# A change to a kernel

A Trainium2 kernel in raw Bass. Each change is traced through the code before it is run; then its result is given, and at the end why.

## The inputs

From the reference program:

~~~python
kernel_name = 'mk_pixart_seq_d1_seqx_r8_99ff40'
~~~

The reference program's inputs, by name, type and shape:

~~~text
x: float32 [8, 256, 128]
cond_1024: float32 [8, 128]
ctx_768: float32 [8, 1601, 96]
L0_xcond_ln1_w: float32 [128]
L0_xcond_ln1_b: float32 [128]
L0_xcond_g1_w: float32 [128, 128]
L0_xcond_g1_b: float32 [128]
L0_xcond_b1_w: float32 [128, 128]
L0_xcond_b1_b: float32 [128]
L0_xcond_ln2_w: float32 [128]
L0_xcond_ln2_b: float32 [128]
L0_xcond_g2_w: float32 [128, 128]
L0_xcond_g2_b: float32 [128]
L0_xcond_b2_w: float32 [128, 128]
L0_xcond_b2_b: float32 [128]
L0_xcond_sa_wq: float32 [128, 1024]
L0_xcond_sa_wkv: float32 [128, 2048]
L0_xcond_sa_wo: float32 [1024, 128]
L0_xcond_sa_bo: float32 [128]
L0_xcond_ca_lnc_w: float32 [96]
L0_xcond_ca_lnc_b: float32 [96]
L0_xcond_ca_wq: float32 [128, 1024]
L0_xcond_ca_wkv: float32 [96, 2048]
L0_xcond_ca_wo: float32 [1024, 128]
L0_xcond_ca_bo: float32 [128]
L0_xcond_ff_w1: float32 [128, 512]
L0_xcond_ff_b1: float32 [512]
L0_xcond_ff_w2: float32 [512, 128]
L0_xcond_ff_b2: float32 [128]
~~~

## The kernel

This version passes the check below. Parts that the changes do not touch are left out, as marked.

~~~python
from contextlib import ExitStack
import concourse.bass as bass
import numpy as np
from concourse import mybir
F32 = mybir.dt.float32
F32R = mybir.dt.float32r
ALU = mybir.AluOpType
ACT = mybir.ActivationFunctionType
AX = mybir.AxisListType
D = 128
DH = 64
PAIR = 2 * DH
N = 256
W = 2 * N
EPS = 1e-5
SCALE = DH ** -0.5
UNROLL = 4
GROUP = 4
SLOTS = 4
class Stage:
    def __init__(self, name, pe, dve, act, pool, sp, xuses=("m", "sum", "o")):
        self.name = name
        orders = [[self.word(w) for w in text.split()] for text in (pe, dve, act, pool, sp)]
        self.pe, self.dve, self.act, self.pool, self.sp = orders
        self.lead = max(by for order in orders for _, _, by in order)
        self.lag = -min(by for order in orders for _, _, by in order)
        self.xuses = [w for w in self.pe if w[0] in xuses]
    @staticmethod
    def word(text):
        what, by = text.split("+") if "+" in text else (text, "0")
        name = what.rstrip("0123456789")
        return name, int("0" + what[len(name):]), int(by)
class Cross(Stage):
    def __init__(self, name, rows, keys, tile, chunk, pe, dve, act, pool, sp):
        super().__init__(name, pe, dve, act, pool, sp, ("q", "v", "m", "sum", "o"))
        self.rows, self.keys, self.tile = rows, keys, tile
        self.tiles = [(a, min(tile, keys - a)) for a in range(0, keys, tile)]
        self.units = [list(range(a, min(a + 2, len(self.tiles)))) for a in range(0, len(self.tiles), 2)]
        cuts = list(range(0, keys, chunk))
        self.chunks = [(a, b - a) for a, b in zip(cuts, cuts[1:] + [keys])]
        self.vgroups = [list(range(a, min(a + 4, len(self.tiles)))) for a in range(0, len(self.tiles), 4)]
        self.width = keys + keys % 2
    def unit_of(self, key):
        return (key - 1) // (2 * self.tile)
# ... lines 45 to 68 stand in the diff
                  "a0+1 s6+-1 p4+-1 v2 a1+1 s0 sum+-1 p5+-1 p6+-1 s1 a2+1 k3+1 p0 o+-1 s2",
                  "ka0+1 am5 kt1+1 kl0+1 kc1+1 am6 nm kt2+1 ka1+1 kc2+1 am0+1 ka2+1 kl1+1 am1+1 rc+-1 "
                  "dv+-1 am2+1 kt3+1 kl2+1 ad+-1 kc3+1 am3+1 ka3+1 kt0+2 am4+1 kc0+2 qt+2 qc+2 kl3+1",
                  "e3+-1 e4+-1 ve0 kh0+1 e5+-1 ve1 qh+1 mr kh1+1 e6+-1 ve2 e0 oe+-1 kh2+1 e1 e2 kh3+1 "
# ... lines 73 to 79 stand in the diff
        def sem(name):
# ... lines 81 to 87 stand in the diff
        mod = sb("mod", [D, 4, B])
        epsc = sb("epsc", [D, 1])
        meanw = sb("meanw", [D, D])
        onesw = sb("onesw", [D, DH])
        ident = sb("ident", [D, D])
        rope = sb("rope", [PAIR, 2 * M])
        ropeq = sb("ropeq", [PAIR, 2 * N])
        kv_w = [sb(f"kv_w{i}", [D, 2 * PAIR]) for i in range(UNROLL)]
# ... lines 96 to 102 stand in the diff
        qrotb = [sb(f"qrot{i}", [PAIR, N]) for i in range(2)]
        KH, KL = ([sb(f"{name}{i}", [PAIR, CROSS.width], F32R) for i in range(2)] for name in ("KH", "KL"))
        QH, QL = ([sb(f"{name}{i}", [PAIR, N], F32R) for i in range(UNROLL)] for name in ("QH", "QL"))
# ... lines 106 to 109 left out
        PR = [sb(f"P{i}", [D, 2, W]) for i in range(4)]
        psum_acc = sb("psum_acc", [D, 2, W])
# ... lines 112 to 114 left out
        oraw = sb("oraw", [PAIR, N])
# ... lines 116 to 136 stand in the diff
        s_ada_mm = sem("adaln_products")
# ... lines 138 to 145 left out
        class LayerNorm:
            def __init__(self, name):
                self.mean = sem(name + "_mean")
                self.centred = sem(name + "_centred")
                self.squared = sem(name + "_squared")
                self.var = sem(name + "_var")
                self.std = sem(name + "_std")
                self.inv = sem(name + "_inverse")
# ... lines 154 to 159 stand in the diff
                self.w = [sem(f"{n}_weights_loaded{i}") for i in range(UNROLL)]
                self.wo = sem(n + "_wo_loaded")
                self.qk = sem(n + "_projected")
# ... lines 163 to 184 left out
        class CrossSteps:
            def __init__(self, a):
# ... lines 187 to 215 left out
                self.oe = sem(n + "_o_read")
                self.sum = sem(n + "_sum")
                self.inv = sem(n + "_sum_inverse")
# ... lines 219 to 225 stand in the diff
                body(j)
# ... lines 227 to 230 left out
        def wait(eng, semaphore, value):
            if value > 0:
# ... lines 233 to 247 stand in the diff
            wait(eng, x.s, times(J, NU) - 2 * NU + a_.unit_of(sum(a_.chunks[c])) + 1)
        def q_free(eng, J):
            wait(eng, x.s, times(J, NU) - (UNROLL - 1) * NU)
# ... lines 251 to 264 left out
        def halves(tile):
# ... lines 266 to 290 stand in the diff
            for dst, source in ((cols, cols_in), (condT, cT_in), (ada, ada_in), (xT, xT_in),
                                (ropeq, rope_in[:, 2 * M:]), (ident, ident_in)):
                sp.dma_start(dst[:], source).then_inc(s_const, 16)
            def self_weights(J, _):
                r = J % UNROLL
                kv, wq, _ = packs["sa"]
# ... lines 297 to 312 stand in the diff
            def cross_weights(J, pair):
                r = J % UNROLL
                kv, wq, _ = packs["ca"]
                wait(sp, x.vp, times(J, NV) - (UNROLL - 1) * NV)
                sp.dma_start(kv_w[r][0:DC, :], kv[pair]).then_inc(x.w[r], 16)
                sp.dma_start(q_w[r][:, :], wq[pair]).then_inc(x.w[r], 16)
# ... lines 319 to 327 left out
            def swap_k(J, c):
                w = a_.chunks[c][1]
                wait(sp, x.kt, times(J, NK) + c + 1)
                for k in range(2):
                    sp.dma_start(swapped[c][k::2, 0:w], turned[c][1 - k::2, 0:w]).then_inc(x.kswap[c], 16)
            def cross_weights_of(J, _):
# ... lines 334 to 344 stand in the diff
            for c in range(NLN):
                sp.wait_ge(s_y, c + 1)
                sp.dma_start(outT[:, c * LNC:(c + 1) * LNC], xT[:, c * LNC:(c + 1) * LNC]
                             ).then_inc(s_out, 16)
            sp.wait_ge(s_out, 16 * NLN)
        @block.gpsimd
        def _(pool):
# ... lines 352 to 368 stand in the diff
                    pool.tensor_tensor(low(J, 0, 0, W), QK[J % 2][:, :], high(J, 0, 0, W).bitcast(F32), ALU.subtract
                                       ).then_inc(z.l, 1)
                def fold(J, _):
                    P = PR[J % 4]
# ... lines 373 to 379 stand in the diff
                    wait(pool, x.qc, times(J, 1) + 1)
# ... lines 381 to 403 left out
                def fold(J, _):
                    wait(pool, x.acc, times(J, NU) + NU - 1)
                    rows = a_.tile
# ... lines 407 to 452 stand in the diff
                    wait(act, z.s, J - UNROLL + 1)
                    copy(high(J, 0, 0, W), QK[J % 2][:, :]).then_inc(z.h, 1)
                def read_v(J, _):
# ... lines 456 to 462 left out
                def exponentials(J, _):
# ... lines 464 to 466 left out
                    act.activation(PR[J % 4][:, :, :], SP[:, :, :], ACT.Exp, scale=SCALE).then_inc(z.e, 1)
                def read_o(J, _):
# ... lines 469 to 475 stand in the diff
                    wait(act, x.qa, times(J, 1) + 1)
                    q_free(act, J)
                    copy(QH[J % UNROLL][:, :], qrotb[J % 2][:, :]).then_inc(x.qh, 1)
# ... lines 479 to 501 left out
                def read_o(J, _):
# ... lines 503 to 520 stand in the diff
                wait(act, s_f, n - 1)
# ... lines 522 to 524 left out
        def _(dve):
            def adaln_vectors():
                dve.wait_ge(s_ada_mm, 1)
                n = 0
                for i in range(2):
# ... lines 530 to 535 left out
                    dve.tensor_scalar(mod[:, 2 * i, :], modt[:, 2 * i, :], cols[:, 4 * i:4 * i + 1], None,
                                      ALU.mult).then_inc(s_mod, 1)
                    dve.scalar_tensor_tensor(out=mod[:, 2 * i + 1, :], in0=modt[:, 2 * i, :],
# ... lines 539 to 568 stand in the diff
            def self_attention():
                def turn(J, _):
# ... lines 571 to 600 left out
                def add(J, _):
                    if J % PAIRS == PAIRS - 1:
# ... lines 603 to 609 stand in the diff
                def turn_q(J, _):
# ... lines 611 to 664 left out
                def divide(J, _):
# ... lines 666 to 668 left out
                    dve.tensor_tensor(oT[:, :], oraw[:, :], XB[:, 0:N], ALU.mult).then_inc(x.ot, 1)
                def add(J, _):
                    wait(dve, x.y, times(J, 1) + 1)
# ... lines 672 to 693 stand in the diff
                dve.tensor_tensor(xT[:, c * LNC:(c + 1) * LNC], xT[:, c * LNC:(c + 1) * LNC],
# ... lines 695 to 727 stand in the diff
                while j >= -a.lead:
# ... lines 729 to 737 left out
            def self_attention():
# ... lines 739 to 779 left out
                def scores(J, _):
# ... lines 781 to 783 left out
                    for t in range(2):
# ... lines 785 to 787 left out
                        for n, (keys, queries) in enumerate(terms):
                            for h in range(2):
# ... lines 790 to 797 stand in the diff
                        for h in range(2):
                            ins = pe.matmul(OB[half(h), 0:N], VS(J)[:, t, half(h)],
# ... lines 800 to 807 left out
                def output(J, _):
                    if J % PAIRS == PAIRS - 1:
                        wait(pe, z.wo, 16 * PAIRS)
                        wait(pe, z.ot, J + 1)
                        x_free(SELF, readers, J, ("o", 0))
                        for p in range(PAIRS):
                            for h in range(2):
                                ins = pe.matmul(XB[half(h), 0:N], o_w[p][:, half(h)], oTs[p][:, :],
# ... lines 816 to 823 stand in the diff
                           "o": (x.added, lambda K, k: K + 1)}
                def loaded(J):
# ... lines 826 to 831 stand in the diff
                                        ainT[:, batch(J) * N:batch(J) * N + N], start=True, stop=True)
                    ins.then_inc(x.qp, 1)
                def project_k(J, c):
                    lo, w = a_.chunks[c]
                    at = batch(J) * M + lo
                    loaded(J)
# ... lines 838 to 844 stand in the diff
                    x_free(a_, readers, J, ("v", g))
                    for k, t in enumerate(a_.vgroups[g]):
# ... lines 847 to 853 stand in the diff
                    (lo, w), last = a_.chunks[u // 2], u == NM - 1
                    w += w % 2
                    wait(pe, x.kh, times(J, NK) + u // 2 + 1)
# ... lines 857 to 909 left out
                def output(J, _):
                    r = J % UNROLL
                    wait(pe, x.wo[r], J // UNROLL * 16 + 16)
                    wait(pe, x.ot, times(J, 1) + 1)
                    x_free(a_, readers, J, ("o", 0))
# ... lines 915 to 942 stand in the diff
                pe.wait_ge(LN3.done, c + 1)
# ... lines 944 to 956 left out
def kernel(**inputs):
    import concourse.bacc as bacc
    from concourse.bass_utils import run_bass_kernel_spmd
# ... lines 960 to 965 stand in the diff
    def packs(p):
        wk, wv = np.split(a[p + "_wkv"], 2, axis=1)
        return np.concatenate([by_pair(wk), by_pair(wv)], axis=2), by_pair(a[p + "_wq"]), \
            a[p + "_wo"].reshape(pairs, PAIR, D_)
    inv = np.float32(1) / (10000.0 ** (np.arange(0, DH, 2) / DH)).astype(np.float32)
    ang = np.arange(M, dtype=np.float32)[:, None] * inv[None, :]
    cos, sin = np.cos(ang).T, np.sin(ang).T
    C = np.tile(np.repeat(cos, 2, axis=0), (2, 1))
    Sg = np.tile(np.stack([sin, -sin], axis=1).reshape(DH, M), (2, 1))
    rope = np.concatenate([C, Sg, C[:, :n], Sg[:, :n]], axis=1)
    ff = a["ff_w1"].shape[1] // D_
    cols = np.stack([a["ln1_w"], a["ln1_b"], a["g1_b"], a["b1_b"], a["ln2_w"], a["ln2_b"], a["g2_b"],
                     a["b2_b"], a["sa_bo"], a["ca_bo"], a["ff_b2"], a["ff_b2"]]
                    + list(a["ff_b1"].reshape(ff, D_)), axis=1)
# ... lines 980 to 986 stand in the diff
        "w1": a["ff_w1"],
# ... lines 988 to 994 left out
    arrays = {k: np.ascontiguousarray(v) for k, v in arrays.items()}
# ... lines 996 to 1002 stand in the diff
    return r.results[0]["outT_dram"].reshape(D_, B, n).transpose(1, 2, 0)
~~~

## The check

Each version is built for the chip and then run in the instruction-level simulator with its race detector on. The run must end, and the outputs must be finite and agree with the reference within bounds. A version can fail by a data race, a semaphore race, a deadlock, NaN or inf, wrong values, a read of memory that it has not written, or a refusal by the build. The simulator fills memory that was never written with NaN and refuses most reads of bytes that still belong to an earlier tile.

## Change 1, to the kernel above

~~~diff
--- before.py
+++ after.py
@@ -45,24 +45,28 @@
     def chunk_of(self, c):
         last = self.tiles[self.units[c][-1]]
         return max(k for k, (a, _) in enumerate(self.chunks) if a < sum(last))
-def block_kernel(nc, xT_in, cT_in, ctxT_in, cols_in, cols96_in, ada_in, packs, w1_in, w2_in,
+def block_kernel(nc, xT_in, cT_in, ctx_in, cols_in, cols96_in, ada_in, packs, w1_in, w2_in,
                  rope_in, ident_in, outT):
     T = xT_in.shape[1]
     B = T // N
-    M = ctxT_in.shape[1] // B
-    DC = ctxT_in.shape[0]
+    M = rope_in.shape[1] // 2 - N
+    DC = cols96_in.shape[0]
+    CT = -(-M // D)
+    CW = CT * DC
+    TAIL = M - (CT - 1) * D
+    CG = -(-CT // 4)
     PAIRS = packs["sa"][0].shape[0]
     STEPS = B * PAIRS
     FF = w1_in.shape[1] // D
     LNC = 512
     NLN = T // LNC
-    CLN = 402
-    NCL = 32
+    CTX = B * M + 56
+    TOK = CTX - B * CW
     SELF = Stage("sa",
-                 "qk+3 sum+-1 p+-1 s v+2 a+2 m+1 o+-1",
-                 "r+2 am+1 t+3 rc+-1 dv+-1 c+3 ad+-1",
-                 "ve+1 mr h+2 oe+-1 e",
-                 "l+2 f",
+                 "qk+3 v+2 sum+-1 p+-1 s a+2 ct m+1 o+-1",
+                 "r+2 am+1 t+3 rc+-1 dv+-1 c+3 ad+-1 cn",
+                 "e mr+1 ca cn ve+3 h+3 oe",
+                 "l+2 cp f cq",
                  "w+3 x+2")
     CROSS = Cross("ca", DC, M, 124, 512,
                   "a3 k0+1 v3+-1 p1+-1 a4 s3+-1 q+1 p2+-1 a5 s4+-1 v0 k1+1 s5+-1 a6 v1 k2+1 p3+-1 m "
@@ -73,7 +77,8 @@
                   "ve3",
                   "c2+-1 c3+-1 qa+1 c4+-1 c5+-1 cf+-1 c6+-1 c1 ql+1",
                   "w+2 k3 k0+1 q+1 k1+1 wo k2+1")
-    assert B == PAIRS == 2 * UNROLL and LNC == 2 * N and NCL * CLN >= B * M
+    assert B == PAIRS == 2 * UNROLL and LNC == 2 * N and T == GROUP * LNC
+    assert all(B * M - b * (M - CW) >= 0 and (M - CW) * b + (512 - 4 * DC) * 3 <= TOK for b in range(B))
     with ExitStack() as ctx:
         def sb(name, shape, dt=F32):
             return ctx.enter_context(nc.sbuf_tensor(name, shape, dt))
@@ -81,7 +86,7 @@
             return ctx.enter_context(nc.semaphore(name))
         xT = sb("xT", [D, T])
         ainT = sb("ainT", [D, T])
-        ctxT_all = sb("ctxT_all", [DC, NCL * CLN])
+        ctxT_all = sb("ctxT_all", [D, CTX])
         cols = sb("cols", [D, cols_in.shape[1]])
         cols96 = sb("cols96", [DC, 2])
         condT = sb("condT", [D, B])
@@ -96,7 +101,6 @@
         q_w = [sb(f"q_w{i}", [D, PAIR]) for i in range(UNROLL)]
         o_w = [sb(f"o_w{i}", [PAIR, D]) for i in range(PAIRS)]
         select = sb("select", [D, GROUP, D])
-        meanw96 = sb("meanw96", [DC, DC])
         turned, swapped = ([sb(f"{name}{i}", [PAIR, W]) for i in range(SLOTS)]
                            for name in ("turned", "swapped"))
         QK = [sb(f"QK{i}", [PAIR, W]) for i in range(2)]
@@ -116,21 +120,24 @@
         oT = sb("oT", [PAIR, N])
         oraws = [sb(f"oraws{i}", [PAIR, N]) for i in range(2)]
         oTs = [sb(f"oTs{i}", [PAIR, N]) for i in range(PAIRS)]
+        csq = [rope[:, i * CW:(i + 1) * CW].rearrange("p (t c) -> p t c", c=DC) for i in range(2)]
+        ctree = sb("ctree", [D, 2 * CT, DC // 2])
+        cmean, cstd = sb("cmean", [D, B * CT]), sb("cstd", [D, B * CT])
         S = [ctx.enter_context(nc.psum_tensor(f"S{i}", [D, 2, W], F32)) for i in range(2)]
         PB = [ctx.enter_context(nc.psum_tensor(f"PB{i}", [D, 512], F32)) for i in range(3)]
         OB = ctx.enter_context(nc.psum_tensor("OB", [D, 512], F32))
         SP, MP, KB, XB = S[0], S[1], PB[0:2], PB[2]
         def vpart(i, k):
             return Vb[i][:, 4 * k:4 * k + 4, :].rearrange("p a b -> p (a b)")
-        xc = [PR[0][:, 0], PR[0][:, 1], PR[1][:, 0], PR[1][:, 1],
-              psum_acc[:, 0], psum_acc[:, 1], PR[2][:, 0], PR[2][:, 1]]
+        xc = [PR[0][:, 0], PR[0][:, 1], PR[1][:, 0], PR[1][:, 1]]
         sq, sd, rstd = [vpart(0, 0), vpart(0, 1)], vpart(1, 0), vpart(1, 1)
         w1_sb, w2_sb = vpart(0, 2), vpart(1, 2)
         hidden_sb = [psum_acc[:, 0], psum_acc[:, 1]]
         ada = vpart(0, 2)
         modt = vpart(1, 2)[:, 0:4 * B].rearrange("p (k b) -> p k b", b=B)
         s_const = sem("constants_loaded")
-        s_ctx = sem("context_loaded")
+        s_cols = sem("context_columns_loaded")
+        s_rope = sem("rotations_loaded")
         s_set = sem("constants_set")
         s_rows = sem("stack_rows_set")
         s_sel = sem("selectors_set")
@@ -154,6 +161,18 @@
                 self.cast = sem(name + "_broadcast")
                 self.unit = sem(name + "_unit")
                 self.done = sem(name + "_done")
+        class ContextNorm:
+            def __init__(self):
+                self.load = [sem(f"ctx_loaded{b}") for b in range(B)]
+                self.tree = sem("ctx_tree")
+                self.mean = sem("ctx_mean")
+                self.centred = sem("ctx_centred")
+                self.squared = sem("ctx_squared")
+                self.std = sem("ctx_std")
+                self.inv = sem("ctx_inverse")
+                self.unit = sem("ctx_unit")
+                self.turned = sem("ctx_transposed")
+                self.done = sem("ctx_done")
         class SelfSteps:
             def __init__(self, a):
                 n = a.name
@@ -219,7 +238,8 @@
                 self.ot = sem(n + "_o_scaled")
                 self.y = sem(n + "_y")
                 self.added = sem(n + "_added")
-        LN1, LNX, LN2, LN3 = LayerNorm("ln1"), LayerNorm("lnx"), LayerNorm("ln2"), LayerNorm("ln3")
+        LN1, LN2, LN3 = LayerNorm("ln1"), LayerNorm("ln2"), LayerNorm("ln3")
+        cx = ContextNorm()
         x, z = CrossSteps(CROSS), SelfSteps(SELF)
         def run_steps(a, body):
             for j in range(-a.lead, STEPS + a.lag):
@@ -233,15 +253,13 @@
                 eng.wait_ge(semaphore, value)
         def half(h):
             return slice(h * DH, (h + 1) * DH)
-        def context(c):
-            return ctxT_all[:, bass.ds(c * CLN, CLN)]
         a_ = CROSS
         NU, NK, NV = len(a_.units), len(a_.chunks), len(a_.vgroups)
         NM = 2 * NK - 1
-        def in_order(order, do):
+        def in_order(order, do, ahead=()):
             def body(j):
                 for what, k, by in order:
-                    if 0 <= j + by < STEPS:
+                    if 0 <= j + by < STEPS and (what, k, j + by) not in ahead:
                         do[what](j + by, k)
             return body
         def k_free(eng, J, c):
@@ -266,25 +284,26 @@
             return tile.rearrange("p (a n) -> p a n", n=N)
         def rows_of(c):
             return a_.tiles[a_.units[c][0]][1], len(a_.units[c]) * N
-        def run_groups(eng, count, order, run):
-            words = [(w.rstrip("0123456789"), int("0" + w.lstrip("abcdefghijklmnopqrstuvwxyzABCDEFGHIJKLMNOPQRSTUVWXYZ")))
-                     for w in order.split()]
-            def body(g, r, new, old):
-                for what, k in words:
-                    if what.islower() and new:
-                        run(what, g, k, r)
-                    if what.isupper() and old:
-                        run(what.lower(), g - 1, k, 1 - r)
-            body(0, 0, True, False)
-            if count > 2:
-                body(1, 1, True, True)
-                body(2, 0, True, True)
-                with eng.Fori(1, count // 2 - 1) as i:
-                    body(2 * i + 1, 1, True, True)
-                    body(2 * i + 2, 0, True, True)
-            if count > 1:
-                body(count - 1, (count - 1) % 2, True, True)
-            body(count, count % 2, False, True)
+        def run_words(order, *tables):
+            for text in order.split():
+                what, k, _ = Stage.word(text)
+                [table[what] for table in tables if what in table][0](k)
+        def first(do, *words):
+            return {w: (lambda k, w=w: do[w](0, k)) for w in words}
+        def tokens(b):
+            return ctxT_all[:, TOK + b * CW:TOK + (b + 1) * CW].rearrange("p (t c) -> p t c", c=DC)
+        def over(stat, lo, hi):
+            return stat[:, lo:hi].rearrange("p (t a) -> p t a", a=1).broadcast_to([D, hi - lo, DC])
+        ROPE = 44
+        SQUARES = {0: 0, 1: 1, 4: 2, 5: 3, 19: 4, 20: 5, 31: 6, 32: 7}
+        ROOTS = {12: 0, 39: 1}
+        INVERSES = {13: 0, 40: 1}
+        TURNS = {J: n for n, J in enumerate(list(range(24, 40)) + list(range(45, 61)))}
+        BLOCKS = [("sum", 0), ("sum", 1), ("var", 0), ("var", 1), ("sum", 2), ("sum", 3), ("var", 2), ("var", 3)]
+        def tree_end(what, g, upto=8):
+            return 8 * BLOCKS.index((what, g)) + upto
+        def turns_before(J):
+            return len([j for j in TURNS if j < J])
         block = ctx.enter_context(nc.Block())
         @block.sync
         def _(sp):
@@ -297,16 +316,20 @@
                 wait(sp, z.v, J - UNROLL + 1)
                 sp.dma_start(kv_w[r][:, :], kv[J % PAIRS]).then_inc(z.w[r], 16)
                 sp.dma_start(q_w[r][:, :], wq[J % PAIRS]).then_inc(z.w[r], 16)
+                for b in ((0, 1), (2, 3), (4,), (5,), (6,), (7,))[J] if J < 6 else ():
+                    sp.dma_start(ctxT_all[:, TOK + b * CW:TOK + (b + 1) * CW], ctx_in[:, b * CW:(b + 1) * CW]
+                                 ).then_inc(cx.load[b], 16)
             def self_swap(J, _):
                 i = J % SLOTS
                 wait(sp, z.t, J + 1)
                 for k in range(2):
                     sp.dma_start(swapped[i][k::2, :], turned[i][1 - k::2, :]).then_inc(z.swap[i], 16)
-                if J < B:
-                    sp.dma_start(ctxT_all[:, J * M:(J + 1) * M], ctxT_in[:, J * M:(J + 1) * M]).then_inc(s_ctx, 16)
                 if J == B:
-                    sp.dma_start(cols96[:], cols96_in).then_inc(s_ctx, 16)
-                    sp.dma_start(rope[:], rope_in[:, 0:2 * M]).then_inc(s_ctx, 16)
+                    sp.dma_start(cols96[:], cols96_in).then_inc(s_cols, 16)
+                if ROPE <= J < ROPE + 4:
+                    lo, hi = ((J - ROPE + i) * M // 2 for i in range(2))
+                    sp.wait_ge(cx.tree, tree_end("var", B // 2 - 1, 2))
+                    sp.dma_start(rope[:, lo:hi], rope_in[:, lo:hi]).then_inc(s_rope, 16)
             for pair in range(PAIRS):
                 sp.dma_start(o_w[pair][:, :], packs["sa"][2][pair]).then_inc(z.wo, 16)
             run_steps(SELF, in_order(SELF.sp, {"w": self_weights, "x": self_swap}))
@@ -334,11 +357,15 @@
                 cross_weights(J, J % PAIRS)
             def cross_out_weights_of(J, _):
                 cross_out_weights(J, J % PAIRS)
+            sp.wait_ge(z.v, STEPS)
+            for J in range(2):
+                cross_weights(J, J)
+            for c in range(2):
+                swap_k(0, c)
             sp.wait_ge(z.added, B)
-            sp.wait_ge(LN2.done, NLN)
-            sp.wait_ge(LNX.done, NCL)
             run_steps(a_, in_order(a_.sp, {"q": swap_q, "k": swap_k, "w": cross_weights_of,
-                                              "wo": cross_out_weights_of}))
+                                              "wo": cross_out_weights_of},
+                                   [("w", 0, 0), ("w", 0, 1), ("k", 0, 0), ("k", 1, 0)]))
             sp.wait_ge(x.pv, NU * STEPS)
             sp.dma_start(w1_sb, w1_in).then_inc(s_w1, 16)
             sp.dma_start(w2_sb, w2_in).then_inc(s_w1, 16)
@@ -352,17 +379,82 @@
             pool.memset(meanw[:], 1.0 / D).then_inc(s_set, 1)
             pool.memset(onesw[:], 1.0).then_inc(s_set, 1)
             pool.memset(epsc[:], EPS).then_inc(s_set, 1)
-            pool.memset(ctxT_all[:, B * M:NCL * CLN], 0.0).then_inc(s_set, 1)
             pool.memset(select[:], 0.0).then_inc(s_sel, 1)
-            pool.memset(meanw96[:, :], 1.0 / DC).then_inc(s_sel, 1)
-            pool.wait_ge(s_sel, 2)
+            pool.wait_ge(s_sel, 1)
             for k in range(GROUP):
                 pool.memset(select[32 * k:32 * k + 1, k], 1.0).then_inc(s_sel, 1)
-                pool.wait_ge(s_sel, k + 3)
+                pool.wait_ge(s_sel, k + 2)
             for i in range(2):
                 pool.memset(KH[i][:, CROSS.keys:CROSS.width].bitcast(F32), 0.0).then_inc(s_rows, 1)
             pool.memset(share[:, :].bitcast(F32), 1.0 / DH).then_inc(s_rows, 1)
+            def tree(what, g, piece):
+                at = tree_end(what, g, 0)
+                out = (cmean if what == "sum" else cstd)[:, 2 * g * CT:2 * (g + 1) * CT].rearrange(
+                    "p (t a) -> p t a", a=1)
+                if piece < 2:
+                    b = 2 * g + piece
+                    wait(pool, cx.tree, at)
+                    if what == "sum":
+                        pool.wait_ge(cx.load[b], 16)
+                        source = tokens(b)
+                    else:
+                        wait(pool, cx.squared, b + 1)
+                        source = csq[piece][:, :, :]
+                    half = DC // 2
+                    pool.tensor_tensor(ctree[:, piece * CT:(piece + 1) * CT, :], source[:, :, 0:half],
+                                       source[:, :, half:DC], ALU.add).then_inc(cx.tree, 1)
+                for n, (levels, w) in enumerate((((2,), (24,)), ((3,), (12,)), ((4, 5), (6, 3)))):
+                    if piece == n + 2:
+                        for level, w in zip(levels, w):
+                            pool.wait_ge(cx.tree, at + level)
+                            pool.tensor_tensor(ctree[:, :, 0:w], ctree[:, :, 0:w], ctree[:, :, w:2 * w], ALU.add
+                                               ).then_inc(cx.tree, 1)
+                if piece == 5:
+                    pool.wait_ge(cx.tree, at + 6)
+                    pool.tensor_tensor(out, ctree[:, :, 0:1], ctree[:, :, 1:2], ALU.add).then_inc(cx.tree, 1)
+                    pool.wait_ge(cx.tree, at + 7)
+                    pool.tensor_tensor(out, out, ctree[:, :, 2:3], ALU.add).then_inc(cx.tree, 1)
+                    if what == "sum":
+                        pool.wait_ge(cx.tree, at + 8)
+                        cols_g = slice(2 * g * CT, 2 * (g + 1) * CT)
+                        pool.tensor_scalar(cmean[:, cols_g], cmean[:, cols_g], 1.0 / DC, None, ALU.mult
+                                           ).then_inc(cx.mean, 1)
+            def quarter(g, piece):
+                b, cuts = 2 * g + piece // 2, (0, (CT + 1) // 2, CT)
+                return b, cuts[piece % 2], cuts[piece % 2 + 1]
+            def centre_context(g, piece):
+                b, lo, hi = quarter(g, piece)
+                part = tokens(b)[:, lo:hi, :]
+                pool.wait_ge(cx.mean, g + 1)
+                pool.tensor_tensor(part, part, over(cmean, b * CT + lo, b * CT + hi), ALU.subtract
+                                   ).then_inc(cx.centred, 1)
+            def scale_context(g, piece):
+                b, lo, hi = quarter(g, piece)
+                part = tokens(b)[:, lo:hi, :]
+                pool.wait_ge(cx.inv, g // 2 + 1)
+                pool.wait_ge(cx.squared, b + 1)
+                pool.tensor_tensor(part, part, over(cstd, b * CT + lo, b * CT + hi), ALU.mult).then_inc(cx.unit, 1)
+            def pieces(what, g):
+                return [(what, g, piece) for piece in range(6 if what in ("sum", "var") else 4)]
+            def context_piece(what, g, piece):
+                if what == "centre":
+                    centre_context(g, piece)
+                elif what == "scale":
+                    scale_context(g, piece)
+                else:
+                    tree(what, g, piece)
             def self_attention():
+                agenda = [p for block in (("var", 0), ("var", 1), ("sum", 2), ("centre", 2), ("scale", 0), ("scale", 1),
+                                          ("sum", 3), ("centre", 3), ("var", 2), ("var", 3)) for p in pieces(*block)]
+                agenda += [None] * 7 + pieces("scale", 2) + pieces("scale", 3)
+                def context_first(J, _):
+                    n = (J - 3) // 2 * 3 + (J - 3) % 2 * 2
+                    if 0 <= n < len(agenda) and agenda[n]:
+                        context_piece(*agenda[n])
+                def context_second(J, _):
+                    n = (J - 3) // 2 * 3 + 1
+                    if (J - 3) % 2 == 0 and 0 <= n < len(agenda) and agenda[n]:
+                        context_piece(*agenda[n])
                 def low_parts(J, _):
                     wait(pool, z.h, J + 1)
                     wait(pool, z.s, J - UNROLL + 1)
@@ -373,7 +465,8 @@
                     wait(pool, z.e, J + 1)
                     wait(pool, z.sum, J - 1)
                     pool.tensor_tensor(added_up(J), P[:, :, 0:N], P[:, :, N:2 * N], ALU.add).then_inc(z.f, 1)
-                run_steps(SELF, in_order(SELF.pool, {"l": low_parts, "f": fold}))
+                run_steps(SELF, in_order(SELF.pool, {"l": low_parts, "f": fold, "cp": context_first,
+                                                     "cq": context_second}))
             def cross():
                 def rotate_q(J, _):
                     i = J % 2
@@ -407,46 +500,32 @@
                     pool.tensor_tensor(psum_acc[0:rows, :, 0:N], psum_acc[0:rows, :, 0:N],
                                        psum_acc[0:rows, :, N:2 * N], ALU.add).then_inc(x.fold, 1)
                 run_steps(a_, in_order(a_.pool, {"qa": rotate_q, "ql": low_q, "c": accumulate, "cf": fold}))
+            for block_ in (("sum", 0), ("centre", 0), ("sum", 1), ("centre", 1)):
+                for p in pieces(*block_):
+                    context_piece(*p)
             self_attention()
             cross()
         @block.scalar
         def _(act):
             def copy(out, in_):
                 return act.activation(out, in_, ACT.Copy)
-            def norm(ln, groups, rows, width, output):
-                def square(c, k):
+            def norm(ln, i, order, *others):
+                def square(c):
                     wait(act, ln.centred, c + 1)
                     wait(act, ln.var, c - 1)
-                    act.activation(sq[k % 2][0:rows, 0:width], xc[k][0:rows, 0:width], ACT.Square
-                                   ).then_inc(ln.squared, 1)
-                def root(g, r):
-                    wait(act, ln.var, (g + 1) * GROUP)
-                    wait(act, ln.inv, g)
-                    act.activation(sd[:, 0:width], (PB[2], OB)[r][:, 0:width], ACT.Sqrt, bias=epsc[:, :]
-                                   ).then_inc(ln.std, 1)
-                def affine(c, k):
+                    act.activation(sq[c % 2][:, :], xc[c][:, :], ACT.Square).then_inc(ln.squared, 1)
+                def root(_):
+                    wait(act, ln.var, GROUP)
+                    act.activation(sd[:, :], XB[:, :], ACT.Sqrt, bias=epsc[:, :]).then_inc(ln.std, 1)
+                def affine(c):
                     wait(act, ln.unit, c + 1)
-                    output(c, xc[k][0:rows, 0:width]).then_inc(ln.done, 1)
-                def run(what, g, k, r):
-                    if what == "square":
-                        square(g * GROUP + k, r * GROUP + k)
-                    if what == "root":
-                        root(g, r)
-                    if what == "out":
-                        affine(g * GROUP + k, r * GROUP + k)
-                run_groups(act, groups, "square0 square1 square2 OUT0 square3 OUT1 OUT2 OUT3 root", run)
-            def adaln(ln, i):
-                def output(c, unit):
                     for h in range(2):
                         b = 2 * c + h
-                        ins = act.activation(ainT[:, b * N:(b + 1) * N], unit[:, h * N:(h + 1) * N],
+                        ins = act.activation(ainT[:, b * N:(b + 1) * N], xc[c][:, h * N:(h + 1) * N],
                                              ACT.Identity, scale=mod[:, 2 * i, b:b + 1],
                                              bias=mod[:, 2 * i + 1, b:b + 1])
-                    return ins
-                norm(ln, NLN // GROUP, D, LNC, output)
-            def context_out(c, unit):
-                return act.activation(context(c), unit, ACT.Identity, scale=cols96[:, 0:1],
-                                      bias=cols96[:, 1:2])
+                    ins.then_inc(ln.done, 1)
+                run_words(order, {"square": square, "root": root, "out": affine}, *others)
             def self_attention():
                 def high_parts(J, _):
                     wait(act, z.r, J + 1)
@@ -469,7 +548,30 @@
                     wait(act, z.pv, J + 1)
                     wait(act, z.ot, J - 1)
                     copy(oraws[J % 2][:, :], OB[:, 0:N]).then_inc(z.oe, 1)
-                run_steps(SELF, in_order(SELF.act, {"h": high_parts, "ve": read_v, "mr": rows_of_max,
+                def context_squares(J, _):
+                    if J in SQUARES:
+                        b = SQUARES[J]
+                        g = b // 2
+                        wait(act, cx.centred, 2 * b + 2)
+                        if g > 0:
+                            wait(act, cx.tree, tree_end("var", g - 1, b % 2 + 1))
+                        act.activation(csq[b % 2][:, :, :], tokens(b), ACT.Square).then_inc(cx.squared, 1)
+                    if J in ROOTS:
+                        g = 2 * ROOTS[J]
+                        columns = slice(g * 2 * CT, (g + 2) * 2 * CT)
+                        wait(act, cx.tree, tree_end("var", g + 1))
+                        act.activation(cstd[:, columns], cstd[:, columns], ACT.Sqrt, bias=epsc[:, :], scale=1.0 / DC
+                                       ).then_inc(cx.std, 1)
+                def context_out(J, _):
+                    if J in TURNS:
+                        b, g = TURNS[J] // CG, TURNS[J] % CG
+                        at, w = b * M + 4 * g * D, min(4 * D, M - 4 * g * D)
+                        if TURNS[J] == 0:
+                            act.wait_ge(s_cols, 16)
+                        wait(act, cx.turned, TURNS[J] + 1)
+                        act.activation(ctxT_all[0:DC, at:at + w], OB[0:DC, 0:w], ACT.Identity,
+                                       scale=cols96[:, 0:1], bias=cols96[:, 1:2]).then_inc(cx.done, 1)
+                run_steps(SELF, in_order(SELF.act, {"cn": context_squares, "ca": context_out, "h": high_parts, "ve": read_v, "mr": rows_of_max,
                                                     "e": exponentials, "oe": read_o}))
             def cross():
                 def high_q(J, _):
@@ -503,18 +605,17 @@
                     wait(act, x.pv, times(J, NU) + NU)
                     wait(act, x.ot, times(J, 1))
                     copy(oraw[:, :], OB[:, 0:N]).then_inc(x.oe, 1)
-                run_steps(a_, in_order(a_.act, {"qh": high_q, "kh": high_k, "ve": read_v,
-                                                       "mr": rows_of_max, "e": exponentials, "oe": read_o}))
-            act.wait_ge(s_set, 4)
+                do = {"qh": high_q, "kh": high_k, "ve": read_v, "mr": rows_of_max, "e": exponentials, "oe": read_o}
+                norm(LN2, 0, "square0 square1 square2 square3 root kh0 kh1 out0 out1 out2 out3", first(do, "kh"))
+                run_steps(a_, in_order(a_.act, do, [("kh", 0, 0), ("kh", 1, 0)]))
+            act.wait_ge(s_set, 3)
             act.wait_ge(s_mod, 8)
-            adaln(LN1, 0)
+            norm_act = "square0 square1 square2 square3 root out0 out1 out2 out3"
+            norm(LN1, 0, norm_act)
             act.wait_ge(s_rows, 3)
             self_attention()
-            adaln(LN2, 0)
-            act.wait_ge(s_ctx, 16 * (B + 2))
-            norm(LNX, NCL // GROUP, DC, CLN, context_out)
             cross()
-            adaln(LN3, 1)
+            norm(LN3, 1, norm_act)
             for n in range(NLN * FF):
                 f = n % FF
                 act.wait_ge(s_h, n + 1)
@@ -539,30 +640,19 @@
                                              scalar=cols[:, 4 * i + 1:4 * i + 2], in1=modt[:, 2 * i + 1, :],
                                              op0=ALU.mult, op1=ALU.add).then_inc(s_mod, 1)
                     n += 2
-            def norm(ln, groups, rows, width, x):
-                def centre(c, k):
+            def norm(ln, order, *others):
+                def centre(c):
                     wait(dve, ln.mean, c + 1)
-                    wait(dve, ln.done, c - 2 * GROUP + 1)
-                    dve.tensor_tensor(xc[k][0:rows, 0:width], x(c), PB[k % 2][0:rows, 0:width], ALU.subtract
+                    dve.tensor_tensor(xc[c][:, :], xT[:, c * LNC:(c + 1) * LNC], SP[:, c % 2, :], ALU.subtract
                                       ).then_inc(ln.centred, 1)
-                def inverse(g):
-                    wait(dve, ln.std, g + 1)
-                    wait(dve, ln.cast, g * GROUP)
-                    dve.reciprocal(rstd[:, 0:width], sd[:, 0:width]).then_inc(ln.inv, 1)
-                def unit(c, k):
+                def inverse(_):
+                    wait(dve, ln.std, 1)
+                    dve.reciprocal(rstd[:, :], sd[:, :]).then_inc(ln.inv, 1)
+                def unit(c):
                     wait(dve, ln.cast, c + 1)
-                    dve.tensor_tensor(xc[k][0:rows, 0:width], xc[k][0:rows, 0:width],
-                                      S[k % GROUP // 2][0:rows, k % 2, 0:width], ALU.mult).then_inc(ln.unit, 1)
-                def run(what, g, k, r):
-                    if what == "centre":
-                        centre(g * GROUP + k, r * GROUP + k)
-                    if what == "inverse":
-                        inverse(g)
-                    if what == "unit":
-                        unit(g * GROUP + k, r * GROUP + k)
-                run_groups(dve, groups, "centre0 centre1 INVERSE centre2 UNIT0 centre3 UNIT1 UNIT2 UNIT3", run)
-            def norm_x(ln):
-                norm(ln, NLN // GROUP, D, LNC, lambda c: xT[:, c * LNC:(c + 1) * LNC])
+                    dve.tensor_tensor(xc[c][:, :], xc[c][:, :], SP[:, c % 2, :], ALU.mult).then_inc(ln.unit, 1)
+                run_words(order, {"centre": centre, "inverse": inverse, "unit": unit}, *others)
+            norm_dve = "centre0 centre1 centre2 centre3 inverse unit0 unit1 unit2 unit3"
             def add_bias(k, n):
                 dve.tensor_scalar(xT[:, :], xT[:, :], cols[:, k:k + 1], None, ALU.add).then_inc(s_bias, 1)
                 dve.wait_ge(s_bias, n)
@@ -603,7 +693,13 @@
                         wait(dve, z.y, batch(J) + 1)
                         x_b = xT[:, batch(J) * N:batch(J) * N + N]
                         dve.tensor_tensor(x_b, x_b, XB[:, 0:N], ALU.add).then_inc(z.added, 1)
-                run_steps(SELF, in_order(SELF.dve, {"t": turn, "c": cosines, "r": rotate, "am": maximum,
+                def context_inverse(J, _):
+                    if J in INVERSES:
+                        g = 2 * INVERSES[J]
+                        columns = slice(g * 2 * CT, (g + 2) * 2 * CT)
+                        wait(dve, cx.std, g // 2 + 1)
+                        dve.reciprocal(cstd[:, columns], cstd[:, columns]).then_inc(cx.inv, 1)
+                run_steps(SELF, in_order(SELF.dve, {"cn": context_inverse, "t": turn, "c": cosines, "r": rotate, "am": maximum,
                                                     "rc": invert, "dv": divide, "ad": add}))
                 dve.wait_ge(z.added, B)
             def cross():
@@ -672,22 +768,20 @@
                     wait(dve, x.added, times(J, 1))
                     x_b = xT[:, batch(J) * N:batch(J) * N + N]
                     dve.tensor_tensor(x_b, x_b, XB[:, 0:N], ALU.add).then_inc(x.added, 1)
-                run_steps(a_, in_order(a_.dve, {
-                    "qt": turn_q, "qc": cosines_q, "kt": turn_k, "kc": cosines_k, "ka": rotate_k, "kl": low_k,
-                    "am": reduce_max, "nm": maximum, "rc": invert, "dv": divide, "ad": add}))
+                do = {"qt": turn_q, "qc": cosines_q, "kt": turn_k, "kc": cosines_k, "ka": rotate_k, "kl": low_k,
+                      "am": reduce_max, "nm": maximum, "rc": invert, "dv": divide, "ad": add}
+                dve.wait_ge(s_rope, 16 * 4)
+                norm(LN2, "centre0 centre1 kt0 centre2 kc0 centre3 kt1 kc1 ka0 inverse ka1 kl0 unit0 kl1 unit1 unit2 "
+                     "unit3 bias", first(do, "kt", "kc", "ka", "kl"), {"bias": lambda k: add_bias(9, 2)})
+                run_steps(a_, in_order(a_.dve, do, [(w, c, 0) for w in ("kt", "kc", "ka", "kl") for c in range(2)]))
                 dve.wait_ge(x.added, STEPS)
             dve.wait_ge(s_const, 16 * 6)
             adaln_vectors()
-            norm_x(LN1)
+            norm(LN1, norm_dve)
             add_bias(8, 1)
             self_attention()
-            norm_x(LN2)
-            add_bias(9, 2)
-            dve.wait_ge(s_ctx, 16 * (B + 2))
-            dve.wait_ge(LN2.done, NLN)
-            norm(LNX, NCL // GROUP, DC, CLN, context)
             cross()
-            norm_x(LN3)
+            norm(LN3, norm_dve)
             add_bias(10, 3)
             for c in range(NLN):
                 dve.wait_ge(s_f, (c + 1) * FF)
@@ -695,33 +789,22 @@
                                   (OB, PB[2])[c % 2][:, :], ALU.add).then_inc(s_y, 1)
         @block.tensor
         def _(pe):
-            def norm(ln, groups, rows, width, x, weights):
-                def mean(c, k):
+            def norm(ln, order, *others):
+                def mean(c):
                     wait(pe, ln.centred, c - 1)
-                    pe.matmul(PB[k % 2][0:rows, 0:width], weights, x(c), start=True, stop=True
+                    pe.matmul(SP[:, c % 2, :], meanw[:, :], xT[:, c * LNC:(c + 1) * LNC], start=True, stop=True
                               ).then_inc(ln.mean, 1)
-                def variance(g, c, k, r):
+                def variance(c):
                     wait(pe, ln.squared, c + 1)
-                    if k == 0:
-                        wait(pe, ln.std, g - 1)
-                    pe.matmul((PB[2], OB)[r][32 * k:32 * k + 32, 0:width], weights[:, 0:32],
-                              sq[k % 2][0:rows, 0:width], start=True, stop=True).then_inc(ln.var, 1)
-                def spread(g, c, k):
-                    wait(pe, ln.inv, g + 1)
-                    wait(pe, ln.unit, c - GROUP + 1)
-                    pe.matmul(S[k // 2][0:rows, k % 2, 0:width], select[:, k, 0:rows], rstd[:, 0:width],
-                              start=True, stop=True).then_inc(ln.cast, 1)
-                def run(what, g, k, r):
-                    if what == "mean":
-                        mean(g * GROUP + k, k)
-                    if what == "var":
-                        variance(g, g * GROUP + k, k, r)
-                    if what == "spread":
-                        spread(g, g * GROUP + k, k)
-                run_groups(pe, groups, "mean0 mean1 var0 mean2 var1 mean3 SPREAD0 SPREAD1 var2 SPREAD2 var3 "
-                           "SPREAD3", run)
-            def norm_x(ln):
-                norm(ln, NLN // GROUP, D, LNC, lambda c: xT[:, c * LNC:(c + 1) * LNC], meanw[:, :])
+                    pe.matmul(XB[32 * c:32 * c + 32, :], meanw[:, 0:32], sq[c % 2][:, :], start=True, stop=True
+                              ).then_inc(ln.var, 1)
+                def spread(c):
+                    wait(pe, ln.inv, 1)
+                    wait(pe, ln.unit, c - 1)
+                    pe.matmul(SP[:, c % 2, :], select[:, c, :], rstd[:, :], start=True, stop=True
+                              ).then_inc(ln.cast, 1)
+                run_words(order, {"mean": mean, "var": variance, "spread": spread}, *others)
+            norm_pe = "mean0 mean1 var0 mean2 var1 mean3 var2 var3 spread0 spread1 spread2 spread3"
             def x_free(a, readers, J, word):
                 i = [w[0:2] for w in a.xuses].index(word)
                 j = J - a.xuses[i][2]
@@ -790,8 +873,19 @@
                                 ins = pe.matmul(SP[:, h, t * N:(t + 1) * N], keys[half(h)], queries[half(h)],
                                                 start=(n == 0), stop=(n == len(terms) - 1))
                     ins.then_inc(z.s, 1)
+                def transposes(J, _):
+                    if J in TURNS:
+                        b, g = TURNS[J] // CG, TURNS[J] % CG
+                        wait(pe, cx.unit, 2 * b + 2)
+                        wait(pe, z.oe, J)
+                        for k, t in enumerate(range(4 * g, min(4 * g + 4, CT))):
+                            w = D if t < CT - 1 else TAIL
+                            ins = pe.matmul(OB[0:DC, k * D:k * D + w], tokens(b)[0:w, t, :], ident[0:w, 0:w],
+                                            start=True, stop=True)
+                        ins.then_inc(cx.turned, 1)
                 def products(J, _):
                     wait(pe, z.oe, J)
+                    wait(pe, cx.done, turns_before(J))
                     wait(pe, z.ve, J + 1)
                     wait(pe, z.e, J + 1)
                     for t in range(2):
@@ -816,8 +910,10 @@
                                                 start=(p == 0), stop=(p == PAIRS - 1))
                         ins.then_inc(z.y, 1)
                 run_steps(SELF, in_order(SELF.pe, {"qk": project, "v": project_v, "a": max_scores, "m": max_rows,
-                                                   "s": scores, "p": products, "sum": sums, "o": output}))
+                                                   "s": scores, "p": products, "sum": sums, "o": output,
+                                                   "ct": transposes}))
                 pe.wait_ge(z.added, B)
+                pe.wait_ge(cx.done, B * CG)
             def cross():
                 readers = {"q": (x.qc, lambda K, k: K + 1), "v": (x.ve, lambda K, k: K * NV + k + 1),
                            "m": (x.mr, lambda K, k: K + 1), "sum": (x.ot, lambda K, k: K + 1),
@@ -826,6 +922,8 @@
                     wait(pe, x.w[J % UNROLL], J // UNROLL * 32 + 32)
                 def project_q(J, _):
                     loaded(J)
+                    if J % (2 * PAIRS) == 0:
+                        pe.wait_ge(LN2.done, J // (2 * PAIRS) + 1)
                     x_free(a_, readers, J, ("q", 0))
                     for h in range(2):
                         ins = pe.matmul(XB[half(h), 0:N], q_w[J % UNROLL][:, half(h)],
@@ -838,7 +936,7 @@
                     wait(pe, x.kl, times(J, NK) + c - 1)
                     for h in range(2):
                         ins = pe.matmul(KB[c % 2][half(h), 0:w], kv_w[J % UNROLL][0:DC, half(h)],
-                                        ctxT_all[:, at:at + w], start=True, stop=True)
+                                        ctxT_all[0:DC, at:at + w], start=True, stop=True)
                     ins.then_inc(x.kp, 1)
                 def project_v(J, g):
                     loaded(J)
@@ -847,7 +945,7 @@
                         lo, w = a_.tiles[t]
                         lo += batch(J) * M
                         for a, b in ((0, DH), (DH, w)):
-                            ins = pe.matmul(XB[a:b, k * PAIR:(k + 1) * PAIR], ctxT_all[:, lo + a:lo + b],
+                            ins = pe.matmul(XB[a:b, k * PAIR:(k + 1) * PAIR], ctxT_all[0:DC, lo + a:lo + b],
                                             kv_w[J % UNROLL][0:DC, PAIR:2 * PAIR], start=True, stop=True)
                     ins.then_inc(x.vp, 1)
                 def max_scores(J, u):
@@ -915,28 +1013,25 @@
                     for h in range(2):
                         ins = pe.matmul(XB[half(h), 0:N], o_w[r][:, half(h)], oT[:, :], start=True, stop=True)
                     ins.then_inc(x.y, 1)
-                run_steps(a_, in_order(a_.pe, {
-                    "q": project_q, "k": project_k, "v": project_v, "a": max_scores,
-                    "m": max_rows, "s": scores, "p": products, "sum": sums, "o": output}))
+                do = {"q": project_q, "k": project_k, "v": project_v, "a": max_scores,
+                      "m": max_rows, "s": scores, "p": products, "sum": sums, "o": output}
+                norm(LN2, "mean0 mean1 k0 var0 mean2 var1 k1 mean3 var2 var3 spread0 spread1 spread2 spread3",
+                     first(do, "k"))
+                run_steps(a_, in_order(a_.pe, do, [("k", 0, 0), ("k", 1, 0)]))
                 pe.wait_ge(x.added, STEPS)
             pe.wait_ge(s_const, 16 * 6)
-            pe.wait_ge(s_set, 4)
-            pe.wait_ge(s_sel, 2 + GROUP)
+            pe.wait_ge(s_set, 3)
+            pe.wait_ge(s_sel, 1 + GROUP)
             for i in range(4):
                 ins = pe.matmul(OB[:, 8 * i:8 * i + B], ada[:, i * D:(i + 1) * D], condT[:, :], start=True,
                                 stop=True)
             ins.then_inc(s_ada_mm, 1)
-            norm_x(LN1)
+            norm(LN1, norm_pe)
             pe.wait_ge(LN1.done, NLN)
             pe.wait_ge(s_rows, 3)
             self_attention()
-            norm_x(LN2)
-            pe.wait_ge(s_ctx, 16 * (B + 2))
-            norm(LNX, NCL // GROUP, DC, CLN, context, meanw96[:, :])
-            pe.wait_ge(LN2.done, NLN)
-            pe.wait_ge(LNX.done, NCL)
             cross()
-            norm_x(LN3)
+            norm(LN3, norm_pe)
             pe.wait_ge(s_w1, 32)
             def hidden(n):
                 c, f = n // FF, n % FF
@@ -960,6 +1055,7 @@
     a = {k.removeprefix("L0_xcond_"): np.asarray(v) for k, v in inputs.items()}
     B, n, D_ = a["x"].shape
     M = a["ctx_768"].shape[1]
+    tiles = -(-M // D_)
     pairs = a["sa_wq"].shape[1] // PAIR
     def by_pair(w):
         return w.reshape(w.shape[0], pairs, PAIR).transpose(1, 0, 2)
@@ -980,7 +1076,8 @@
     arrays = {
         "xT": a["x"].transpose(2, 0, 1).reshape(D_, B * n),
         "condT": a["cond_1024"].T,
-        "ctxT": a["ctx_768"].transpose(2, 0, 1).reshape(-1, B * M),
+        "ctx": np.pad(a["ctx_768"], ((0, 0), (0, tiles * D_ - M), (0, 0))).reshape(B, tiles, D_, -1)
+        .transpose(2, 0, 1, 3).reshape(D_, -1),
         "cols": cols,
         "cols96": np.stack([a["ca_lnc_w"], a["ca_lnc_b"]], axis=1),
         "ada": np.concatenate([a["g1_w"], a["b1_w"], a["g2_w"], a["b2_w"]], axis=1),
@@ -996,7 +1093,7 @@
     nc = bacc.Bacc("TRN2", target_bir_lowering=False, num_devices=1)
     t = {k: nc.dram_tensor(k + "_dram", v.shape, F32, kind="ExternalInput").ap() for k, v in arrays.items()}
     out = nc.dram_tensor("outT_dram", (D_, B * n), F32, kind="ExternalOutput").ap()
-    block_kernel(nc, t["xT"], t["condT"], t["ctxT"], t["cols"], t["cols96"], t["ada"],
+    block_kernel(nc, t["xT"], t["condT"], t["ctx"], t["cols"], t["cols96"], t["ada"],
                  {p: (t[p + "_kv"], t[p + "_wq"], t[p + "_wo"]) for p in ("sa", "ca")},
                  t["w1"], t["w2"], t["rope"], t["ident"], out)
     r = run_bass_kernel_spmd(nc, [{k + "_dram": v for k, v in arrays.items()}], core_ids=[0])
~~~

### Trace

**Step 1. Hunks in order.**
- Constants: M comes from `rope_in`; `CT`, `CW`, `TAIL`, `CG`, `CTX`, `TOK` are new. SELF word orders change on PE, DVE, ACT, Pool.
- Asserts change. `ctxT_all` becomes `[D, CTX]`, `meanw96` goes, and `csq` (aliasing `rope`), `ctree`, `cmean`, `cstd` arrive. `xc` shrinks to four halves of PR[0], PR[1].
- Semaphores: `s_ctx` is split into `s_cols` and `s_rope`; `ContextNorm` is added; LNX goes.
- `run_groups` becomes `run_words`; the SQUARES, ROOTS, INVERSES, TURNS and BLOCKS tables are added.
- SP: per-batch context loads, rope in four pieces, early cross weights and swaps.
- Pool: trees, centring, scaling. ACT: squares, roots, transposed output `ca`. DVE: reciprocals `cn`. PE: transposes `ct` into OB.
- LayerNorms now use SP for mean and spread and XB for variance. LN2 is interleaved with the first cross keys.
- Host: `ctx` is padded into token tiles.

**Step 2. Sizes.** Old padding 32·402 = 12864, the +56, seven `a` units, four chunks and 96 channels fit M = 1601, DC = 96. Then CT = 13, CW = 1248, TAIL = 65, CG = 4, CTX = 12864, TOK = 2880. The second assert at b = 7 gives 353·7 + 384 = 2855 ≤ 2880. `csq` needs 2496 of rope's 3202 columns. `ctree`, `cmean` and `cstd` add about 5.7 KiB less `meanw96`; lines 106 to 109 and 112 to 114 are left out, so no total can be formed.

**Step 3. Does the transposed output overwrite unread tokens?** Output (b, g) ends at 1601b + 512(g+1); unread tokens start at 2880 + 1248b + 384(g+1). The gap is 2880 − 353b − 128(g+1), at least 25 for b = 7, g = 2. For g = 3 the output ends at 1601(b+1), below 2880 + 1248(b+1) through b = 6, and b = 7 is the last. No overlap.

**Step 4. Do the tree counts agree with `tree_end`?** Pieces 0 and 1 add one each, pieces 2 and 3 one each, piece 4 two, piece 5 two: eight. Widths run 48, 24, 12, 6, 3, then two adds. Block order on Pool is sum0, sum1, var0, var1, sum2, sum3, var2, var3, matching BLOCKS. Counts hold.

**Step 5. Can the agenda deadlock?** An odd J runs entries 3k and 3k+1, an even J entry 3k+2, with k = (J−3)//2. var0 pieces 0 and 1 run at J = 3; ACT squares b = 2, 3 at J = 4, 5 wait on them. var1 ends with entry 11 at J = 10, and the root is at J = 12, the inverse at J = 13. scale0 starts at J = 17, scale1 ends at J = 22, and the first turn is J = 24. centre3 ends at J = 29 and square b = 7 is at J = 32; var3 pieces 0 and 1 run at J = 33 and 34, and its last entry, 51, at J = 37, before root J = 39. Scale2 and scale3 run at J = 42 to 47; turns resume at 45 with b = 4 needing unit 10, met at J = 43. SP waits for tree 58 at swap 44, met at Pool J = 34. No cycle appears in printed code. The slot wait in self `read_v`, now at `ve+3`, is left out.

**Step 6. Rope and context columns.** `csq` is last read by var3 pieces 0 and 1, exactly the 58 that SP waits for; `s_rope` 64 covers all four pieces. Tail transposes read `[0:65, t, :]` with `ident[0:65, 0:65]` and write 96×65, and `min(512, 65)` columns are read. Every byte is written first.

**Step 7. LN2.** mean(2) waits centred ≥ 1; spread0 follows inv, which follows all centres and squares; spread(c) waits unit ≥ c−1. `sd` and XB are ordered by std. k0 and k1 use KB, separate from SP and XB. Weights wait `z.v` = 64, and `cx.done` 32 is waited on PE before k0 and k1. Sound as printed; the bodies of cross `a` and `s` are partly left out.

**Step 8. OB, shared by products and transposes.** PE order is `qk+3 v+2 sum+-1 p+-1 s a+2 ct m+1 o+-1`. Iteration j issues p(j−1), then ct(j); iteration j+1 issues p(j). So OB is written by ct(J), read by ACT's `ca` for J, and then overwritten by p(J).

The entry side: `transposes` has `wait(pe, z.oe, J)`, so the reader of p(J−1) has finished. That side is closed.

The exit side: does p(J) wait for `ca`(J)? `wait(pe, cx.done, turns_before(J))` counts `j < J`. At J = 24, TURNS starts at 24, so turns_before(24) = 0, and `wait` skips zero. At J = 25 it is 1, the output of J = 24, while ct(25) has already been issued. At J = 39 it is 15, although 16 turns have been issued. The wait is always one short.

**Step 9. Does another wait cover it?** ACT's order is `e mr+1 ca cn ve+3 h+3 oe`. p(24) waits `z.e` ≥ 25, met by e(24), which stands before `ca`(24). `z.ve` ≥ 25 is met by ve(24), issued at ACT iteration 21. `z.oe` ≥ 24 is oe(23), from iteration 23. sum(24), just before p(24), shares XB after m(25); its reader is mr(25), also ahead of `ca`(24) on ACT. f(24) needs e(24). Pool's l(26) needs h(26), from ACT iteration 23.

What PE takes in between, qk(28) and v(27), could only be covered if a left-out line waited for h(27), ve(27) or oe(24). ve(27) follows v(27) itself, h(27) feeds a(27), which comes after p(24), and oe(24) follows p(24). Nothing upstream of p(24) can naturally carry `ca`(24).

**Step 10. What happens.** ct(24) fills OB[0:96, 0:512]. ACT takes mr(25), then reads OB for `ca`(24). PE, once mr(25) is done, runs sum(24) and p(24), whose outputs go to `OB[half(h), 0:N]`, the same bank, partitions and first 256 columns. The PSUM page says hardware neither arbitrates nor stalls a TensorE write against a ScalarE read of one bank and quadrant. The pair is unordered in every one of the 32 turns.

**Step 11. Weighing.** Tables, loads, trees and the LayerNorm rewrite hold where printed. The unordered pair is p(J) against `ca`(J) in OB, first at J = 24, which the race detector should report. Wrong context values would be a consequence, met later. Space and the unseen `read_v` wait are lesser doubts. The forecast is a data race.

Verdict before the run: it fails with a data race (chance of passing: 8 in 100).

### Result

The version failed with a data race.

~~~text
PsumBankConflict: PSUM bank conflict (core 0): PE WRITE(OB) and the earlier Activation READ(OB) both use PSUM bank 7, partitions 0-31, and nothing orders them: the earlier instruction is Activation instruction #150 and engine PE is only synchronized with Activation instructions through #149.
Prior Instruction I-4475 : ACT Activation wait:S[ctx_transposed]>=1 out=[dt.float32@ctxT_all_set:[[12864, 96], [1, 512]]] in=[dt.float32@OB_set:[[512, 96], [1, 512]], dt.float32@cols96_set+1:[[2, 96], [1, 1]], dt.float32@cols96_set:[[2, 96], [1, 1]], 0] func=ActivationFunctionType.Identity  update:S[ctx_done]++1
Current Instruction I-17147 :  PE Matmult wait:S[sa_exp]>=25 out=[dt.float32@OB_set:[[512, 64], [1, 256]]] in=[dt.float32@P0_set:[[1024, 128], [1, 256]], dt.float32@V0_set:[[1664, 128], [1, 64]]] start_tensor_calc=True stop_tensor_calc=False tile_size=(128, 64) tile_position=(0, 0) 
~~~

## Trying a fix

Step 8 found it. The Activation read of OB is instruction #150, the output of turn 24, which makes `ctx_done` 1. The PE write, waiting `sa_exp` >= 25, is product 24, for which `turns_before(24)` is 0. The count must include turn J itself.

~~~diff
--- before.py
+++ after.py
@@ -886,5 +886,5 @@
                 def products(J, _):
                     wait(pe, z.oe, J)
-                    wait(pe, cx.done, turns_before(J))
+                    wait(pe, cx.done, turns_before(J + 1))
                     wait(pe, z.ve, J + 1)
                     wait(pe, z.e, J + 1)
~~~

Product J now waits for every output through turn J, which closes all 32 pairs; the next transpose inherits that order. The new risk is a deadlock: `ca`(J) needs ct(J) and mr(J+1), whose matmuls PE issues in iteration J, while p(J) comes in J+1, and `oe` for J follows `ca`(J). No cycle appears. Left-out lines and later phases that the run never reached, LN2 beside the cross keys above all, keep some doubt. Chance of passing: 85 in 100.

The patched version passed the check.

The patched version passed, so the detector finds the read and product ordered, and no deadlock or later fault appeared; it was not run on a chip. The patch cures the fault and adds no other order: where J is no turn, the count is unchanged. It gives up the overlap of `ca`(J) with p(J) and with what PE has queued behind p(J). The same wait in `sums`, just ahead, would also serve but hold more matmuls back.

## Why change 1 failed

The rule is that a new writer of a shared bank and quadrant may start only when every reader on another engine of the previous contents there has finished. Here it decides on the same-step use, because PE's order puts ct(J) before p(J). Before the change the self-attention steps, as far as they are printed, put only products into OB, and `z.oe` ordered each against its reader; the context norm ran after those steps.

A chip could be harmed (not run): the Trainium skill's PSUM page says a TensorE write and a ScalarE read of one bank and quadrant at the same time raise `PSUM_COLLISION` and mostly give the reader wrong data.

The trace in hindsight. The forecast was right, by the right cause. Steps 8 and 9 decided it: the count 0 at J = 24, and no other wait reaching `ca`.

One false phrase, in step 8: "The wait is always one short". It is one short only where J is a turn. `turns_before(40)` is 16, and all 16 issued turns are counted through J = 44. The finding is untouched.

Step 9's list of what PE takes in between is incomplete: `o+-1` also issues o(23) after ct(24), since 23 is the last pair of its batch, and its waits were not weighed. Step 9 rested partly on left-out waits; the message confirms its conclusion. The patched version, one line away, settles the doubts on space, the unseen `read_v` wait and the cross bodies for the check.

To carry over. When a second producer and reader share a PSUM bank with an existing one, run the first shared step by hand: a guard that counts earlier uses must include the use issued in the same step if that use stands ahead on the writing engine's queue, unless another wait already orders its reader before the write.
